# A change to a kernel

A Trainium2 kernel in raw Bass. Each change is traced through the code before it is run; then its result is given, and at the end why.

## The inputs

From the reference program:

~~~python
kernel_name = 'mk_xattn_ffn_d4_seqx_r8_65de11'
~~~

The reference program's inputs, by name, type and shape:

~~~text
x: float32 [2, 256, 512]
ctx_4096: float32 [2, 512, 512]
mask_1x1xSxS2_ff0: float32 [1, 1, 256, 512]
L0_xattn_x1_scale: float32 [1]
L0_xattn_x1_zp: float32 [1]
L0_xattn_x2_scale: float32 [1]
L0_xattn_x2_zp: float32 [1]
L0_ffn_qweight: int32 [8, 512, 16]
L0_ffn_lut4: float32 [512, 16]
L0_ffn_lut8: float32 [512, 256]
L0_ffn_bias: float32 [512]
L1_xattn_Wq_d: float32 [512, 64]
L1_xattn_W_qk: float32 [64, 512]
L1_xattn_Wkv_d: float32 [512, 32]
L1_xattn_Wv_u: float32 [32, 512]
L1_ffn_w_gate: float32 [1376, 512]
L1_ffn_w_up: float32 [1376, 512]
L1_ffn_w_down: float32 [512, 1376]
L1_ffn_s_gate: float32 [1]
L1_ffn_s_up: float32 [1]
L1_ffn_s_down: float32 [1]
L2_xattn_q_proj_w: float32 [4096, 512]
L2_xattn_k_proj_w: float32 [1024, 512]
L2_xattn_v_proj_w: float32 [1024, 512]
L2_xattn_o_proj_w: float32 [512, 4096]
L2_xattn_q_norm_w: float32 [128]
L2_xattn_k_norm_w: float32 [128]
L2_ffn_router_weight: float32 [64, 512]
L2_ffn_router_bias: float32 [64]
L2_ffn_expert_bias: float32 [64, 512]
L3_xattn_conv_w: float32 [1, 2, 7]
L3_xattn_bn_gamma: float32 [1]
L3_xattn_bn_beta: float32 [1]
L3_ffn_Wb: float32 [512, 512]
L3_ffn_bias: float32 [512]
L3_ffn_Wr: float32 [8, 512]
L3_ffn_A: float32 [8, 16, 512]
L3_ffn_Bm: float32 [8, 512, 16]
~~~

## The kernel

This version passes the check below. Parts that the changes do not touch are left out, as marked.

~~~python
from contextlib import ExitStack
import numpy as np
import concourse.bass as bass
from concourse import mybir
F32, BF16, I32, U16, F32R = mybir.dt.float32, mybir.dt.bfloat16, mybir.dt.int32, mybir.dt.uint16, mybir.dt.float32r
ALU = mybir.AluOpType
ACT = mybir.ActivationFunctionType
AX = mybir.AxisListType
P = 128
B, SEQ, D = 2, 256, 512
CTX = 512
TILES = B * SEQ // P
TPB = SEQ // P
KT = D // P
CTILES = B * CTX // P
CPB = CTX // P
EPS = 1e-5
ROUND = 1.5 * 2.0 ** 23
BANKS = 8
class Own:
    def __init__(self, engine, semaphore):
        self.engine, self.semaphore, self.count = engine, semaphore, 0
# ... lines 23 to 25 left out
    def wait(self):
        self.engine.wait_ge(self.semaphore, self.count)
class Core:
    def __init__(self, nc, stack):
        self.nc, self.stack, self.norms, self.turned, self.label = nc, stack, 0, 0, ""
        self.used, self.stale = [], []
        sb = self.sbuf
        self.x = sb("x", [P, TILES, D], F32)
        self.xn = sb("xn", [P, TILES, D], F32)
        self.xnT = sb("xnT", [P, KT, TILES * P], F32)
        self.ctxT = sb("ctxT", [P, KT, B * CTX], F32)
        self.ident = sb("ident", [P, P], F32)
        self.ident16 = sb("ident16", [P, P], BF16)
        self.ones = sb("ones", [P, P], F32)
        self.minus_half = sb("minus_half", [P, 8], F32)
        self.stats = sb("stats", [P, TILES, 6], F32)
        self.meanvar = sb("meanvar", [P, TILES, 2], F32)
        self.varep = sb("varep", [P, TILES], F32)
        self.rstd = sb("rstd", [P, TILES], F32)
        bisection_buffers(self)
        self.bank = [stack.enter_context(nc.psum_tensor(f"bank{i}", [P, 512], F32)) for i in range(BANKS)]
        self.vown = Own(nc.vector, self.keep("vector_own"))
        self.pown = Own(nc.gpsimd, self.keep("gpsimd_own"))
        self.aown = Own(nc.scalar, self.keep("scalar_own"))
        self.variance_ready = self.keep("variance_ready")
        self.rstd_ready = self.keep("rstd_ready")
        self.xn_ready = self.keep("xn_ready")
        self.xnT_in_psum = self.keep("xnT_in_psum")
        self.down_psum = self.keep("down_psum")
        self.last_updated = self.keep("last_updated")
        self.down_scale = self.sbuf("down_scale", [P, TILES], F32)
        self.xnT_ready = self.keep("xnT_ready")
        self.x_loaded = self.keep("x_loaded")
        self.tile_variance = self.keep("tile_variance")
        self.tile_rstd = self.keep("tile_rstd")
        self.tile_xn = self.keep("tile_xn")
        self.tile_norms = 0
        self.ctxT_loaded = self.keep("ctxT_loaded")
    def sbuf(self, name, shape, dtype, stack=None, side="left"):
        return (stack or self.stack).enter_context(self.nc.sbuf_tensor(self.label + name, shape, dtype, side=side))
    def sem(self, name):
        self.used.append(self.nc.alloc_semaphore(name=name))
        return self.used[-1]
# ... lines 69 to 74 left out
    def keep(self, name):
        return self.stack.enter_context(self.nc.semaphore(name))
# ... lines 77 to 79 left out
def after(step, steps=1):
# ... lines 81 to 83 left out
class LoopOwn:
    def __init__(self, engine, semaphore, i, per, base):
        self.engine, self.semaphore, self.i, self.per, self.base, self.count = engine, semaphore, i, per, base, 0
# ... lines 87 to 89 left out
    def wait(self):
        value = self.base + self.count
        self.engine.wait_ge(self.semaphore, value if self.i is None else self.i * self.per + value)
class StepOwn:
    def __init__(self, engine, semaphore, step, per):
        self.engine, self.semaphore, self.step, self.per, self.count = engine, semaphore, step, per, 0
# ... lines 96 to 98 left out
    def wait(self):
        self.engine.wait_ge(self.semaphore, at(self.step, self.per, self.count))
# ... lines 101 to 116 left out
        to, source = k.xn[:, t, :], k.x[:, t, :]
# ... lines 118 to 140 left out
def tile_norms_vector(k, n, ready=None):
    v, own = k.nc.vector, k.vown
# ... lines 143 to 175 left out
def tile_variance_vector(k, t):
    v, own = k.nc.vector, k.vown
# ... lines 178 to 181 left out
    v.tensor_scalar(k.varep[:, t:t + 1], k.meanvar[:, t, 1:2], EPS, None, ALU.add).then_inc(k.tile_variance, 1)
def tile_rows_vector(k, n, t):
    v = k.nc.vector
    v.wait_ge(k.tile_rstd, TILES * n + t + 1)
    v.tensor_scalar(k.xn[:, t, :], k.x[:, t, :], k.meanvar[:, t, 0:1], k.rstd[:, t:t + 1],
                    ALU.subtract, ALU.mult).then_inc(k.tile_xn, 1)
# ... lines 188 to 193 left out
        tile_norm_gpsimd(k, n, t)
INNER = 1376
IT1 = -(-INNER // P)
# ... lines 197 to 209 stand in the diff
        self.sums = small("sums", [P, 3], F32)
        self.bound = small("bound", [P, 2, 3], F32)
# ... lines 212 to 219 stand in the diff
        self.loaded = [k.keep(f"tw_loaded{p}") for p in range(2)]
        self.stored = [k.keep(f"tw_stored{p}") for p in range(2)]
def ternary_of(array, w, f, rows, width, tall):
# ... lines 223 to 225 left out
def ternary_load(k, i, loads_before):
    tw, sp = k.ternary, k.nc.sync
    w, f, rows, width = tw.PIECES[i]
# ... lines 229 to 233 left out
    sp.dma_start(target, source).then_inc(tw.loaded[n % 2], 16)
def ternary_sums_sync(k, first, end):
    tw, sp = k.ternary, k.nc.sync
# ... lines 237 to 241 left out
    tw, sp = k.ternary, k.nc.sync
# ... lines 243 to 245 left out
def ternary_sums_scalar(k, i):
    tw, a = k.ternary, k.nc.scalar
# ... lines 248 to 250 left out
    a.wait_ge(tw.loaded[i % 2], 16 * (i // 2 + 1))
    raw = tw.raw[0:rows, i % 2, 0:width]
    a.activation(raw, raw, ACT.Abs, accum_out=tw.total[0:rows, i:i + 1]).then_inc(tw.summed, 1)
def ternary_sums_vector(k, i):
    tw, v = k.ternary, k.nc.vector
# ... lines 256 to 261 left out
    tw, pe = k.ternary, k.nc.tensor
# ... lines 263 to 265 left out
    tw, v = k.ternary, k.nc.vector
# ... lines 267 to 269 left out
        last = k.vown(v.tensor_reduce(tw.sums[:, w:w + 1], bank[:, tw.FIRST_OF[w]:tw.FIRST_OF[w + 1]], AX.X, ALU.add))
# ... lines 271 to 281 left out
def ternary_round_gpsimd(k):
    tw, g = k.ternary, k.nc.gpsimd
    g.wait_ge(tw.bounds_ready, 1)
    for i, (w, f, rows, width) in enumerate(tw.PIECES):
# ... lines 286 to 289 left out
        raw = tw.raw[0:rows, n % 2, 0:width]
# ... lines 291 to 297 left out
    tw, sp = k.ternary, k.nc.sync
# ... lines 299 to 317 left out
def layer0(k, dram):
    nc, n, m, lw, following = k.nc, k.norms, k.turned, k.latent, k.tile_norms
# ... lines 320 to 330 left out
    with ExitStack() as s:
# ... lines 332 to 361 left out
        WT, C, X, Y, KEYS = k.bank[0:2], k.bank[2:4], k.bank[2:4], k.bank[4:8], (k.bank[1], k.bank[3])
        ROWS = k.bank[0][:, 256:256 + TILES]
        weight_bank = lambda o: (k.bank[0], k.bank[2], k.bank[3], k.bank[2])[o]
        with nc.Block(no_gpsimd_drain=True) as block:
# ... lines 366 to 569 left out
            def _(pe):
# ... lines 571 to 647 left out
                pe.wait_ge(lw.ctx_loaded, 32)
# ... lines 649 to 667 left out
HEADS1, LQ, LKV = 16, D // 8, D // 16
class ContextParts:
    def __init__(self, k, stack):
        self.parts = k.sbuf("context_parts", [P, 2, KT, B * CTX], F32R, stack, side="right")
        self.high, self.low = k.keep("context_high"), k.keep("context_low")
def context_split(k):
    c, g = k.context, k.nc.gpsimd
    for f in range(KT):
        g.tensor_copy(c.parts[:, 0, f, :], k.ctxT[:, f, :]).then_inc(c.high, 1)
        g.wait_ge(c.high, f + 1)
        g.tensor_tensor(c.parts[:, 1, f, :], k.ctxT[:, f, :], c.parts[:, 0, f, :], ALU.subtract).then_inc(c.low, 1)
class LatentWeights:
    def __init__(self, k, stack):
# ... lines 681 to 688 stand in the diff
        self.qk_loaded, self.ctx_loaded, self.wq_loaded, self.wqk_high, self.wqk_low, self.wv_high, self.keys_psum, \
            self.keys_high = (k.keep("l1w_" + x) for x in ("qk_loaded", "ctx_loaded", "wq_loaded", "wqk_high", "wqk_low",
                                                           "wv_high", "keys_psum", "keys_high"))
def latent_loads(k, dram):
    lw, sp = k.latent, k.nc.sync
    sp.dma_start(lw.raw_qk[:, :], dram["wqk8"]).then_inc(lw.qk_loaded, 16)
    sp.dma_start(lw.wkv[:, :, :], dram["wkv4"].rearrange("(f p) c -> p f c", p=P)).then_inc(lw.ctx_loaded, 16)
    sp.dma_start(lw.raw_v[:, :], dram["wv4"]).then_inc(lw.ctx_loaded, 16)
    sp.dma_start(lw.wq[:, :, :], dram["wq2"].rearrange("(f p) c -> p f c", p=P)).then_inc(lw.wq_loaded, 16)
def latent_weights_split(k):
    lw, g = k.latent, k.nc.gpsimd
    g.wait_ge(lw.qk_loaded, 16)
    g.tensor_copy(lw.wqk[:, 0, :], lw.raw_qk[:, :]).then_inc(lw.wqk_high, 1)
    g.wait_ge(lw.wqk_high, 1)
    g.tensor_tensor(lw.wqk[:, 1, :], lw.raw_qk[:, :], lw.wqk[:, 0, :], ALU.subtract).then_inc(lw.wqk_low, 1)
def layer1_attention(k, dram):
    nc, n, m, lw = k.nc, k.tile_norms - 1, k.turned, k.latent
    k.turned += 1
    following = k.tile_norms
# ... lines 708 to 718 left out
    with ExitStack() as s:
# ... lines 720 to 735 left out
        S_ = {x: k.sem(f"l1a_{x}") for x in names}
        S, T, O, Q, X = k.bank[0:3], k.bank[3:5], k.bank[5], k.bank[6], k.bank[7]
        first = k.bank[0:2]
# ... lines 739 to 741 left out
        pair_out = lambda p: (p // (HEADS // 2), slice(p % (HEADS // 2) * 2, p % (HEADS // 2) * 2 + 2))
# ... lines 743 to 747 left out
        with nc.Block(no_gpsimd_drain=True) as block:
            @block.sync
# ... lines 750 to 755 stand in the diff
                context_split(k)
                ternary_round_gpsimd(k)
# ... lines 758 to 760 left out
            def _(pe):
# ... lines 762 to 829 left out
                pe.wait_ge(lw.wq_loaded, 16)
# ... lines 831 to 836 left out
                pe.wait_ge(lw.wqk_low, 1)
# ... lines 838 to 847 left out
                for u in range(UNITS):
# ... lines 849 to 859 left out
                    if u == 10:
                        pe.wait_ge(S_["values_ready"], B * CPB)
# ... lines 862 to 867 stand in the diff
                def value_copy(r):
                    v.wait_ge(S_["values_psum"], r + 1)
                    v.tensor_copy(values[:, r, :], value_bank(r)[:, :]).then_inc(S_["values_ready"], 1)
                def queries_low(p):
# ... lines 872 to 874 left out
                    v.tensor_tensor(now, pair_bank(p)[P // 2:P, :].rearrange("p (h q) -> p h q", h=2), now, ALU.subtract)\
# ... lines 876 to 880 left out
                def divide_mixed(t):
                    v.wait_ge(S_["probs_ready"], HEADS * (t + 1))
                    v.reciprocal(inverse[:, :], sums[:, t, :]).then_inc(S_["inverse_ready"], 1)
                    v.wait_ge(S_["inverse_ready"], t + 1)
                    v.wait_ge(S_["mixed_psum"], t + 1)
                    if t >= 1:
                        v.wait_ge(S_["x_updated"], t)
# ... lines 888 to 891 left out
                def add_mixed(t):
                    v.wait_ge(S_["mixed_ready"], t + 1)
                    v.tensor_tensor(k.x[:, t, :], k.x[:, t, :], mixed[:, :], ALU.add).then_inc(S_["x_updated"], 1)
# ... lines 895 to 921 left out
                for u in range(UNITS):
# ... lines 923 to 932 left out
                    if u % HEADS == 8 and u > HEADS:
                        v.wait_ge(S_["x_updated"], tile(u))
# ... lines 935 to 946 left out
                    if u in (2, 4, 6):
                        ternary_sums_vector(k, len(TernaryWeights.PIECES) - 3 + (2, 4, 6).index(u))
# ... lines 949 to 953 left out
                    if u in COUNT_AT:
                        bisection_count(k, own, counts)
                        counts += 1
# ... lines 957 to 962 stand in the diff
                own.wait()
                v.wait_ge(k.tile_xn, TILES * (following + 1) - 1)
            @block.scalar
            def _(a):
                def queries_high(p):
                    a.wait_ge(S_["queries_psum"], p + 1)
                    b, heads = pair_out(p)
                    a.copy(queriesT[:, b, heads, :], pair_bank(p)[:, :].rearrange("p (h q) -> p h q", h=2))\
                     .then_inc(S_["queries_high"], 1)
                def exponentials(u):
# ... lines 973 to 975 left out
                    a.activation(probs[:, u % 4, :], S[u % 3][:, :], ACT.Exp, bias=negmax[:, tile(u), head(u):head(u) + 1],
                                 accum_out=sums[:, tile(u), head(u):head(u) + 1]).then_inc(S_["probs_ready"], 1)
# ... lines 978 to 985 left out
                def copy_mixed(t):
# ... lines 987 to 989 left out
                    a.copy(mixedT[:, :], O[:, :]).then_inc(S_["mixedT_ready"], 1)
# ... lines 991 to 1002 left out
                for u in range(UNITS):
# ... lines 1004 to 1006 left out
                        copy_turned(u)
                    for p in pairs_at(u):
# ... lines 1009 to 1034 stand in the diff
        gamma = k.sbuf("gamma", [P, TILES], F32, s)
        gammae = k.sbuf("gammae", [P, TILES], F32, s)
        ginv = k.sbuf("ginv", [P, TILES], F32, s)
# ... lines 1038 to 1058 stand in the diff
                k.group_weights.load_kv(0)
                k.group_weights.load_q(0)
            @block.gpsimd
            def _(g):
                k.clear_stale()
                tile_norm_gpsimd(k, n, TILES - 1)
                first_group_split(k)
                for t in range(TPB):
# ... lines 1067 to 1081 stand in the diff
                        rows = P if half == 0 else TAIL
                        source = T[half][:, :].bitcast(BF16).rearrange("p (f c) -> p f c", f=8)
                        if half == 0:
                            a.copy(x8T[:, 0:8, t * P:(t + 1) * P], source).then_inc(x8T_ready, 1)
                        else:
                            k.aown(a.copy(x8T[:, 8:IT - 1, t * P:(t + 1) * P], source[:, 0:IT - 9, :]))
# ... lines 1088 to 1094 stand in the diff
                        a.activation(relu[:, i % 2, 0:c1 - c0], G[i % 2][:, 0:c1 - c0], ACT.Relu,
                                     scale=gate_scale[:, t:t + 1]).then_inc(relu_ready, 1)
                        a.wait_ge(relu_ready, i + 1)
                        if i >= 2:
# ... lines 1099 to 1140 stand in the diff
                    v.wait_ge(gate_ready, i + 1)
                    if t >= 2:
                        v.wait_ge(x8_ready, t - 1)
                    v.scalar_tensor_tensor(inner[:, t % 2, c0:c1], U[i % 2][:, 0:c1 - c0], up_scale[:, t:t + 1],
                                           gate[:, i % 2, 0:c1 - c0], ALU.mult, ALU.mult).then_inc(inner_ready, 1)
                def magnitude(t):
                    v.wait_ge(inner_ready, NC * (t + 1))
# ... lines 1148 to 1153 left out
                    own(v.reciprocal(ginv[:, t:t + 1], gammae[:, t:t + 1]))
# ... lines 1155 to 1157 left out
                def rounded(t):
                    if t >= 2:
                        v.wait_ge(x8T_psum, 2 * (t - 1))
                    v.tensor_scalar(x8[:, t % 2, :], inner[:, t % 2, :], ROUND, ROUND, ALU.add, ALU.subtract).then_inc(x8_ready, 1)
                def update(t):
# ... lines 1163 to 1170 stand in the diff
                    if t + 1 < TILES:
                        inner_chunk(t + 1, 0)
                    own.wait()
                    rounded(t)
                    if t + 1 < TILES:
                        inner_chunk(t + 1, 1)
                    if t >= 2:
                        update(t - 2)
                        v.wait_ge(x_updated, t - 1)
                        tile_variance_vector(k, t - 2)
                    if t + 1 < TILES:
                        inner_chunk(t + 1, 2)
                own.wait()
                for t in range(TPB):
                    tile_rows_vector(k, following, t)
# ... lines 1186 to 1201 stand in the diff
                        rows = P if f < IT - 1 else TAIL
                        half = f // 8
                        if f % 8 == 0 and t >= 1:
                            pe.wait_ge(x8T_ready, 2 * (t - 1) + half + 1)
                        last = pe.transpose(T[half][:, :].bitcast(BF16)[0:rows, f % 8 * P:(f % 8 + 1) * P],
                                            x8[:, t % 2, f * P:f * P + rows], k.ident16[:, :])
# ... lines 1208 to 1214 stand in the diff
                            pe.wait_ge(loaded[c], 32)
                        if i >= 2:
                            pe.wait_ge(relu_ready, i - 1)
# ... lines 1218 to 1225 stand in the diff
                        pe.wait_ge(loaded[NC], 32)
                    if t >= 2:
                        pe.wait_ge(x_updated, t - 1)
                    for f in range(IT):
                        rows = P if f < IT - 1 else TAIL
                        if f % 8 == 0:
                            pe.wait_ge(x8T_ready, 2 * t + f // 8 + 1)
                        last = pe.matmul(O[t % 2][:, :], x8T[0:rows, f, t * P:(t + 1) * P], wd[0:rows, f, :],
# ... lines 1234 to 1242 stand in the diff
                turn8(1)
                gate_up(3)
                down(1)
                turn8(2)
                pe.wait_ge(relu_ready, NC * TILES)
                pe.wait_ge(k.group_weights.kv_low, 1)
                pe.wait_ge(k.context.low, KT)
# ... lines 1250 to 1255 left out
PARTS = ((0, 0), (0, 1), (1, 0))
GROUPS2, HD2, REP2 = 8, 128, 4
# ... lines 1258 to 1264 stand in the diff
        self.wkv = sb("wkv2", [P, 2, KT, 2 * HD2], F32R)
        self.raw_kv = sb("raw_kv", [P, KT, 2 * HD2], F32)
        self.raw_q = sb("raw_qo", [P, KT, GW2], F32)
        self.wq_dram = dram["wqT"].rearrange("(f p) (g c) -> g p f c", p=P, c=GW2)
        self.wkv_dram = dram["wkvT"].rearrange("(f p) (g c) -> g p f c", p=P, c=2 * HD2)
        self.kv_loaded, self.q_loaded, self.kv_high, self.q_high, self.kv_low, self.q_low = (k.keep("l2w_" + x) for x in (
            "kv_loaded", "q_loaded", "kv_high", "q_high", "kv_low", "q_low"))
    def load_kv(self, group):
        self.sp.dma_start(self.raw_kv[:, :, :], self.wkv_dram[group]).then_inc(self.kv_loaded, 16)
    def load_q(self, group):
        self.sp.dma_start(self.raw_q[:, :, :], self.wq_dram[group]).then_inc(self.q_loaded, 16)
# ... lines 1276 to 1281 left out
        last = g.tensor_tensor(gw.wkv[:, 1, f:f + 2], gw.raw_kv[:, f:f + 2, :], gw.wkv[:, 0, f:f + 2], ALU.subtract)
# ... lines 1283 to 1287 left out
        last = g.tensor_tensor(gw.wq[:, 1, f], gw.raw_q[:, f, :], gw.wq[:, 0, f], ALU.subtract)
# ... lines 1289 to 1297 left out
def layer2_attention(k, dram):
# ... lines 1299 to 1303 left out
    CHUNKS = 1 + TPB
# ... lines 1305 to 1314 left out
    with ExitStack() as s:
# ... lines 1316 to 1331 left out
        weights = k.sbuf("norm_weights", [P, 2], F32, s)
# ... lines 1333 to 1344 left out
        S, T, V, R, J = k.bank[0:2], k.bank[2:4], k.bank[4], k.bank[5], k.bank[6:8]
# ... lines 1346 to 1364 left out
        with nc.Block(no_gpsimd_drain=True) as block:
            @block.sync
            def _(sp):
# ... lines 1368 to 1375 left out
                def run(step, last=False):
                    if step[1] % 2 == 1:
                        if not last:
                            sp.wait_ge(gw.kv_low, group(step) + 2)
                            gw.load_kv(group(step) + 2)
                        sp.wait_ge(gw.q_low, group(step) + 2)
                        load_o(group(step))
                        if not last:
                            sp.wait_ge(S_["o_low"], 2 * group(step) + 2)
                            gw.load_q(group(step) + 2)
                    spread_inverse(step)
# ... lines 1387 to 1403 left out
            def _(g):
# ... lines 1405 to 1442 left out
                def run(step, first=False, last=False):
                    following, before = after(step), after(step, -1)
                    odd = step[1] % 2 == 1
                    own = StepOwn(g, S_["gpsimd_steps"], following, 2 * CHUNKS)
                    if not first:
                        scale_heads(before, 0)
                        scale_heads(before, 1)
                    if odd:
                        o_weights_low(step, 0)
                    if not last:
                        norm(following, own, KEYS)
                    if odd:
                        o_weights_low(step, 1)
                    if last:
                        return
                    norm(following, own, 0)
                    if not odd:
                        kv_weights_low(step)
                    norm(following, own, 1)
                    if not odd:
                        q_weights_low(step)
# ... lines 1464 to 1478 left out
            def _(pe):
                def product(out, stationary, moving, half=None):
                    count = len(stationary)
                    tiles = range(count) if half is None else range(count)[half * count // 2:(half + 1) * count // 2]
# ... lines 1483 to 1590 left out
                def run(step, first=False, last=False):
                    following, before = after(step), after(step, -1)
                    for u in range(UNITS):
                        fill(step, u, first, last)
                        turn_probs(step, u)
                        if u + 2 < UNITS:
                            scores(step, u + 2)
                        elif not last:
                            scores(following, u + 2 - UNITS)
                        if u == 0 and not first:
                            mix(before, PAIRS - 1)
                        if u == 2:
                            mix(step, 0)
                        if u == 5:
                            mix(step, 1)
                        if u == 6:
                            mix(step, 2)
                        if not last and u in (4, 5, 6):
                            turn_rows(following, TURNS[u - 4])
# ... lines 1610 to 1645 left out
            def _(a):
                def sum_squares(c, h, source):
                    return a.activation(squares[:, h, :], source, ACT.Square,
                                        accum_out=ssq[:, c, h:h + 1])
# ... lines 1650 to 1700 left out
                def q_weights_high(group, half):
                    if half == 0:
                        a.wait_ge(gw.q_loaded, 16 * group + 16)
                    tiles = slice(half * KT // 2, (half + 1) * KT // 2)
# ... lines 1705 to 1710 left out
                def run(step, first=False, last=False):
                    following, before = after(step), after(step, -1)
                    odd = step[1] % 2 == 1
                    for u in range(UNITS):
                        if u == 1 and not first:
                            copy_mixed(before, PAIRS - 1)
                        if not last:
                            if u in (2, 3):
                                copy_kv(following, u - 2)
                            if u == 4:
                                copy_q(following, 0)
                            if u in (5, 6, 7):
                                rowsT_high(following, TURNS[u - 5])
                            if u == 5:
                                copy_q(following, 1)
                        if u in (3, 6, 7):
                            copy_mixed(step, (3, 6, 7).index(u))
                        if u + 1 < UNITS:
                            exponentials(step, u + 1)
                        elif not last:
                            exponentials(following, 0)
                        probsT_high(step, u)
                        if odd and u == 1:
                            o_weights_high(step)
                        if not odd and u == 4:
                            kv_weights_high(group(step) + 1)
                        if not odd and u in (5, 6):
                            q_weights_high(group(step) + 1, u - 5)
# ... lines 1739 to 1893 left out
def bisection_start_count(k, own, j):
    own.wait()
    for r in (2 * j, 2 * j + 1):
        own(k.nc.vector.tensor_scalar(k.flags[:, r % 2], row_tile(k.ctxT, r), 0.0, 0.0, ALU.is_ge, ALU.add,
                                      accum_out=k.counts[:, r:r + 1]))
# ... lines 1899 to 1928 left out
def choose_piece(k, own, r, piece):
# ... lines 1930 to 1932 left out
    if piece == 0:
        for j in two:
            own(v.tensor_scalar(k.flags[:, j], row[j], limit[:, r + j:r + j + 1], 0.0, ALU.is_gt, ALU.add,
                                accum_out=k.above[:, r + j:r + j + 1]))
# ... lines 1937 to 1966 left out
def tail(k, dram):
# ... lines 1968 to 1975 left out
    with ExitStack() as s:
        sb = lambda name, shape, dtype=F32: k.sbuf(name, shape, dtype, s)
# ... lines 1978 to 1991 left out
        beta = sb("bn_beta", [P, 1])
# ... lines 1993 to 2022 left out
        T = k.bank[0:2]
# ... lines 2024 to 2026 left out
        with nc.Block(no_gpsimd_drain=True) as block:
# ... lines 2028 to 2059 left out
            def _(pe):
# ... lines 2061 to 2101 left out
                for j, (blk, c) in enumerate((blk, c) for blk in (1, 0, 2) for c in range(2)):
                    first, end = max(0, 1 - blk), min(KT, KT + 1 - blk)
# ... lines 2104 to 2151 left out
            def _(v):
# ... lines 2153 to 2192 left out
                for b in range(B):
                    xnT = k.xnT[:, :, b * SEQ:(b + 1) * SEQ]
# ... lines 2195 to 2235 left out
                v.tensor_scalar(z[:, :, :, :], z[:, :, :, :], 0.0, None, ALU.max).then_inc(S_["relu_ready"], 1)
# ... lines 2237 to 2305 left out
            def _(a):
# ... lines 2307 to 2324 left out
                for f in range(KT):
                    a.copy(wb[:, 0, f, :], raw_wb[:, f, :]).then_inc(S_["wb_high"], 1)
                for b in range(B):
                    for branch in range(BRANCHES):
                        a.wait_ge(S_["parts_ready"], 2 * b + branch + 1)
                        for f in range(KT):
                            last = a.activation(gated[:, branch, f, b, :], parts[:, branch, f, b, :], ACT.Copy,
                                                accum_out=features[:, 1, f, branch, b:b + 1])
                        last.then_inc(S_["sums_ready"], 1)
                a.wait_ge(S_["relu_ready"], 1)
# ... lines 2335 to 2348 left out
                a.copy(lowT[:, :], k.bank[6][:, :]).then_inc(S_["lowT_ready"], 1)
def build(nc, dram, out):
    ternary = [nc.dram_tensor(f"ternary{w}", (INNER, D) if w == DOWN else (D, INNER), BF16, kind="Internal").ap()
               for w in range(3)]
    inverse = nc.dram_tensor("inverse_sums", (P, 8), F32, kind="Internal").ap()
    with ExitStack() as stack:
        k = Core(nc, stack)
        k.inverse_dram = inverse
        def run(*layers):
# ... lines 2358 to 2373 stand in the diff
    a = {n: np.ascontiguousarray(v) for n, v in inputs.items()}
    ctx = a.pop("ctx_4096")
    a["ctx"] = ctx
    a["ctxT"] = np.ascontiguousarray(ctx.reshape(B * CTX, D).T)
# ... lines 2378 to 2380 left out
    parameters = np.stack([a.pop("L0_xattn_" + x) for x in ("x1_scale", "x1_zp", "x2_scale", "x2_zp")], axis=1)
    parameters = np.repeat(parameters, P, axis=0)
# ... lines 2383 to 2412 left out
def kernel(**inputs):
# ... lines 2414 to 2418 left out
    arrays, dram = {}, {}
    for name, a in layout({n: _np.asarray(v) for n, v in inputs.items()}).items():
        arrays[f"in_{name}"] = a
        dram[name] = nc.dram_tensor(f"in_{name}", a.shape, _mybir.dt.from_np(a.dtype), kind="ExternalInput").ap()
# ... lines 2423 to 2425 left out
~~~

## The check

Each version is built for the chip and then run in the instruction-level simulator with its race detector on. The run must end, and the outputs must be finite and agree with the reference within bounds. A version can fail by a data race, a semaphore race, a deadlock, NaN or inf, wrong values, a read of memory that it has not written, or a refusal by the build. The simulator fills memory that was never written with NaN and refuses most reads of bytes that still belong to an earlier tile.

## Change 1, to the kernel above

~~~diff
--- before.py
+++ after.py
@@ -197,13 +197,90 @@
 TAIL1 = INNER - (IT1 - 1) * P
 PIECE = 3 * D
 GATE, UP, DOWN = range(3)
+class Carried:
+    CHUNKS = [(c, min(c + 512, INNER)) for c in range(0, INNER, 512)]
+    RAW_QK, RAW, RAW_V = 16 * P, 2 * PIECE, D
+    WEIGHTS, ROUNDED = RAW_QK + RAW + RAW_V, PIECE
+    def __init__(self, k, stack):
+        words = k.sbuf("carried", [P, self.WEIGHTS + self.ROUNDED], F32, stack)
+        self.raw_qk = words[:, 0:self.RAW_QK]
+        self.raw = words[:, self.RAW_QK:self.RAW_QK + self.RAW].rearrange("p (j c) -> p j c", j=2)
+        self.raw_v = words[:, self.RAW_QK + self.RAW:self.WEIGHTS]
+        rounded = words[:, self.WEIGHTS:].bitcast(BF16)
+        self.rounded = rounded.rearrange("p (j c) -> p j c", j=2)
+        weights = words[:, 0:self.WEIGHTS].bitcast(BF16)
+        self.wgu = [weights[:, 2 * KT * c0:2 * KT * c1].rearrange("p (w f c) -> p w f c", w=2, f=KT) for c0, c1 in self.CHUNKS]
+        self.x4 = rounded[:, 0:TILES * D].rearrange("p (t c) -> p t c", t=TILES)
+        self.x4T = rounded[:, TILES * D:TILES * D + TPB * D].rearrange("p (f c) -> p f c", f=KT)
+class Quantised:
+    SQRT7 = float(np.float32(np.sqrt(7.0)))
+    def __init__(self, k):
+        self.beta, self.betae, self.binv, self.gate_scale, self.up_scale = (
+            k.sbuf("x4_" + x, [P, TILES], F32) for x in ("beta", "betae", "binv", "gate_scale", "up_scale"))
+        self.beta_ready, self.x4_ready, self.x4T_psum, self.x4T_ready, self.scales_ready = (
+            k.keep("x4_" + x) for x in ("beta_ready", "ready", "T_psum", "T_ready", "scales_ready"))
+        self.loaded = [k.keep(f"wgu_loaded{c}") for c in range(len(Carried.CHUNKS))]
+def half_tiles(h):
+    return slice(h * TPB, (h + 1) * TPB)
+def x4_loads(k):
+    tw, sp = k.ternary, k.nc.sync
+    for c, (c0, c1) in enumerate(Carried.CHUNKS):
+        for w in (GATE, UP):
+            sp.dma_start(k.carried.wgu[c][:, w], tw.scratch[w].rearrange("(f p) c -> p f c", p=P)[:, :, c0:c1])\
+              .then_inc(k.x4.loaded[c], 16)
+def x4_magnitude_scalar(k, n, t):
+    q, a = k.x4, k.nc.scalar
+    a.wait_ge(k.tile_xn, TILES * n + t + 1)
+    a.activation(k.xnT[:, t, :], k.xn[:, t, :], ACT.Abs, accum_out=q.beta[:, t:t + 1]).then_inc(q.beta_ready, 1)
+def x4_inverse_vector(k, h):
+    q, v, own, half = k.x4, k.nc.vector, k.vown, half_tiles(h)
+    v.wait_ge(q.beta_ready, TPB * (h + 1))
+    own(v.tensor_scalar(q.beta[:, half], q.beta[:, half], 1.0 / D, None, ALU.mult))
+    own.wait()
+    own(v.tensor_scalar(q.betae[:, half], q.beta[:, half], EPS, None, ALU.add))
+    own.wait()
+    own(v.reciprocal(q.binv[:, half], q.betae[:, half]))
+def x4_scaled_vector(k, h):
+    q, v, own = k.x4, k.nc.vector, k.vown
+    own.wait()
+    for t in range(h * TPB, (h + 1) * TPB):
+        own(v.tensor_scalar(k.xn[:, t, :], k.xn[:, t, :], q.SQRT7, q.binv[:, t:t + 1], ALU.mult, ALU.mult))
+def x4_rounded_vector(k, h):
+    v, own = k.nc.vector, k.vown
+    own.wait()
+    for t in range(h * TPB, (h + 1) * TPB):
+        own(v.tensor_scalar(k.xn[:, t, :], k.xn[:, t, :], ROUND, ROUND, ALU.add, ALU.subtract))
+def x4_clipped_vector(k, h):
+    q, v, own = k.x4, k.nc.vector, k.vown
+    own.wait()
+    for t in range(h * TPB, (h + 1) * TPB):
+        v.tensor_scalar(k.carried.x4[:, t, :], k.xn[:, t, :], -8.0, 7.0, ALU.max, ALU.min).then_inc(q.x4_ready, 1)
+def x4_scales_vector(k, h):
+    q, v, own, half, wscale = k.x4, k.nc.vector, k.vown, half_tiles(h), k.ternary.wscale
+    own(v.tensor_scalar(q.betae[:, half], q.beta[:, half], q.SQRT7, 1.0 / q.SQRT7, ALU.mult, ALU.mult))
+    own.wait()
+    own(v.tensor_scalar(q.up_scale[:, half], q.betae[:, half], wscale[:, UP:UP + 1], None, ALU.mult))
+    own(v.tensor_scalar(q.gate_scale[:, half], q.betae[:, half], wscale[:, GATE:GATE + 1], None, ALU.mult))
+    own.wait()
+    v.engine_nop().then_inc(q.scales_ready, 1)
+def x4_turn_tensor(k, t, banks):
+    q, pe = k.x4, k.nc.tensor
+    pe.wait_ge(q.x4_ready, t + 1)
+    for f in range(KT):
+        last = pe.transpose(banks[t % 2][:, 0:256].bitcast(BF16)[:, f * P:(f + 1) * P],
+                            k.carried.x4[:, t, f * P:(f + 1) * P], k.ident16[:, :])
+    last.then_inc(q.x4T_psum, 1)
+def x4_turned_scalar(k, t, banks, out):
+    q, a = k.x4, k.nc.scalar
+    a.wait_ge(q.x4T_psum, t + 1)
+    a.copy(out[:, :, t % 2 * P:(t % 2 + 1) * P],
+           banks[t % 2][:, 0:256].bitcast(BF16).rearrange("p (f c) -> p f c", f=KT)).then_inc(q.x4T_ready, 1)
 class TernaryWeights:
     PIECES = [(GATE, f, P, INNER) for f in range(KT)] + [(UP, f, P, INNER) for f in range(KT)] + \
              [(DOWN, f, P, 3 * D) for f in (0, 3, 6)] + [(DOWN, 9, P, D), (DOWN, 10, TAIL1, D)]
     FIRST_OF = (0, 4, 8, 13)
     SUMMED_EARLY = 8
-    def __init__(self, k, stack, dram, scratch):
-        sb = lambda name, shape, dtype: k.sbuf("tw_" + name, shape, dtype, stack)
+    def __init__(self, k, dram, scratch):
         small = lambda name, shape, dtype: k.sbuf("tw_" + name, shape, dtype)
         self.dram, self.scratch = dram, scratch
         self.total = small("total", [P, len(self.PIECES)], F32)
@@ -212,8 +289,6 @@
         self.winv = small("winv", [P, 3], F32)
         self.wscale = small("wscale", [P, 3], F32)
         self.scales = small("scales", [P, 3], F32)
-        self.raw = sb("raw", [P, 2, PIECE], F32)
-        self.rounded = sb("rounded", [P, 2, PIECE], BF16)
         names = ("scales_loaded", "zeroed", "summed", "total_psum", "totals_taken", "bounds_ready", "rounded_ready")
         self.scales_loaded, self.zeroed, self.summed, self.total_psum, self.totals_taken, self.bounds_ready, \
             self.rounded_ready = (k.keep("tw_" + x) for x in names)
@@ -681,8 +756,7 @@
         sb = lambda name, shape, dtype: k.sbuf("l1_" + name, shape, dtype, stack)
         self.wq = sb("wq", [P, KT, 2 * LQ], F32)
         self.wkv = sb("wkv", [P, KT, P], F32)
-        self.raw_v = sb("raw_v", [P, D], F32)
-        self.raw_qk = sb("raw_qk", [P, HEADS1 * P], F32)
+        self.raw_v, self.raw_qk = k.carried.raw_v, k.carried.raw_qk
         self.wqk = sb("wqk", [P, 2, HEADS1 * P], F32R)
         self.wv = sb("wv", [P, D], F32R)
         self.keysT = sb("keysT", [P, B, CTX], F32R)
@@ -750,6 +824,8 @@
             def _(sp):
                 ternary_sums_sync(k, TernaryWeights.SUMMED_EARLY + 2, len(TernaryWeights.PIECES))
                 ternary_round_sync(k)
+                sp.wait_ge(lw.wqk_low, 1)
+                x4_loads(k)
             @block.gpsimd
             def _(g):
                 k.clear_stale()
@@ -862,6 +938,8 @@
                         ternary_totals_tensor(k, X)
                 mix(UNITS // 4 - 1, range(CPB))
                 turn_mixed(TILES - 1)
+                for t in range(TPB):
+                    x4_turn_tensor(k, t, T)
             @block.vector
             def _(v):
                 own = k.vown
@@ -957,6 +1035,12 @@
                         if counts == 4:
                             bisection_update(k, own)
                 assert counts == 4, counts
+                x4_inverse_vector(k, 0)
+                x4_scaled_vector(k, 0)
+                x4_rounded_vector(k, 0)
+                for p in range(2):
+                    v.wait_ge(k.ternary.stored[p], 16 * ((len(TernaryWeights.PIECES) + p) // 2))
+                x4_clipped_vector(k, 0)
                 divide_mixed(TILES - 1)
                 add_mixed(TILES - 1)
                 v.wait_ge(S_["x_updated"], TILES)
@@ -1009,26 +1093,22 @@
                         queries_high(p)
                     if u % HEADS == 2 and u > HEADS:
                         copy_mixed(tile(u) - 1)
+                for t in range(TPB):
+                    x4_magnitude_scalar(k, following, t)
                 copy_mixed(TILES - 1)
+                for t in range(TPB):
+                    x4_turned_scalar(k, t, T, k.carried.x4T)
 def layer1_ffn(k, dram):
     nc, n, following = k.nc, k.tile_norms - 1, k.tile_norms
     k.tile_norms += 1
     tw = k.ternary
     I, IT, TAIL, wscale = INNER, IT1, TAIL1, tw.wscale
-    CHUNKS = [(c, min(c + 512, I)) for c in range(0, I, 512)]
+    CHUNKS, wgu, q = Carried.CHUNKS, k.carried.wgu, k.x4
     NC = len(CHUNKS)
-    SQRT7 = float(np.float32(np.sqrt(7.0)))
     with ExitStack() as s:
-        wgu = k.sbuf("wgu", [P, 2, KT, I], BF16, s)
         wd = k.sbuf("wd", [P, IT, D], BF16, s)
-        t1 = k.sbuf("t1", [P, TILES, D], F32, s)
-        x4 = k.sbuf("x4", [P, TILES, D], BF16, s)
-        x4T = k.sbuf("x4T", [P, KT, TILES * P], BF16, s)
-        beta = k.sbuf("beta", [P, TILES], F32, s)
-        betae = k.sbuf("betae", [P, TILES], F32, s)
-        binv = k.sbuf("binv", [P, TILES], F32, s)
-        gate_scale = k.sbuf("gate_scale", [P, TILES], F32, s)
-        up_scale = k.sbuf("up_scale", [P, TILES], F32, s)
+        x4T = (k.carried.x4T, k.sbuf("x4T", [P, KT, TPB * P], BF16, s))
+        gate_scale, up_scale = q.gate_scale, q.up_scale
         relu = k.sbuf("relu", [P, 2, 512], F32, s)
         gate = k.sbuf("gate", [P, 2, 512], F32, s)
         inner = k.sbuf("inner", [P, 2, I], F32, s)
@@ -1038,21 +1118,15 @@
         x8 = k.sbuf("x8", [P, 2, I], BF16, s)
         x8T = k.sbuf("x8T", [P, IT, TILES * P], BF16, s)
         down_scale, down_psum = k.down_scale, k.down_psum
-        loaded = [k.sem(f"l1f_loaded_{x}") for x in range(NC)] + [k.sem("l1f_loaded_down")]
-        x4_ready, x4T_psum, x4T_ready, gate_psum, up_psum, relu_ready, gate_ready, inner_ready, x8_ready, x8T_psum, \
-            x8T_ready, x_updated, gate_scale_ready = (k.sem(f"l1f_{x}") for x in (
-                "x4_ready", "x4T_psum", "x4T_ready", "gate_psum", "up_psum", "relu_ready", "gate_ready", "inner_ready",
-                "x8_ready", "x8T_psum", "x8T_ready", "x_updated", "gate_scale_ready"))
-        beta_ready = k.sem("l1f_beta_ready")
-        half = lambda h: slice(h * TPB, (h + 1) * TPB)
+        loaded = q.loaded + [k.sem("l1f_loaded_down")]
+        gate_psum, up_psum, relu_ready, gate_ready, inner_ready, x8_ready, x8T_psum, \
+            x8T_ready, x_updated = (k.sem(f"l1f_{x}") for x in (
+                "gate_psum", "up_psum", "relu_ready", "gate_ready", "inner_ready",
+                "x8_ready", "x8T_psum", "x8T_ready", "x_updated"))
         G, U, T, O = k.bank[0:2], k.bank[2:4], k.bank[4:6], k.bank[6:8]
         with nc.Block(no_gpsimd_drain=True) as block:
             @block.sync
             def _(sp):
-                for c, (c0, c1) in enumerate(CHUNKS):
-                    for w in (GATE, UP):
-                        sp.dma_start(wgu[:, w, :, c0:c1], tw.scratch[w].rearrange("(f p) c -> p f c", p=P)[:, :, c0:c1])\
-                          .then_inc(loaded[c], 16)
                 sp.dma_start(wd[:, 0:IT - 1, :], tw.scratch[DOWN][0:(IT - 1) * P, :].rearrange("(f p) c -> p f c", p=P))\
                   .then_inc(loaded[NC], 16)
                 sp.dma_start(wd[0:TAIL, IT - 1, :], tw.scratch[DOWN][(IT - 1) * P:I, :]).then_inc(loaded[NC], 16)
@@ -1067,15 +1141,7 @@
                     tile_norm_gpsimd(k, following, t)
             @block.scalar
             def _(a):
-                def x4T_copy(t):
-                    a.wait_ge(x4T_psum, t + 1)
-                    a.copy(x4T[:, :, t * P:(t + 1) * P],
-                           T[t % 2][:, 0:256].bitcast(BF16).rearrange("p (f c) -> p f c", f=KT)).then_inc(x4T_ready, 1)
-                for t in range(TILES):
-                    a.wait_ge(k.tile_xn, TILES * n + t + 1)
-                    a.activation(t1[:, t, :], k.xn[:, t, :], ACT.Abs, accum_out=beta[:, t:t + 1]).then_inc(beta_ready, 1)
-                x4T_copy(0)
-                x4T_copy(1)
+                x4_magnitude_scalar(k, n, 2)
                 def x8T_copy(t):
                     for half, (first, last) in enumerate(((0, 8), (8, IT))):
                         a.wait_ge(x8T_psum, 2 * t + half + 1)
@@ -1088,7 +1154,7 @@
                             a.copy(x8T[0:TAIL, IT - 1, t * P:(t + 1) * P], source[0:TAIL, IT - 9, :])\
                              .then_inc(x8T_ready, 1)
                 for t in range(TILES):
-                    a.wait_ge(gate_scale_ready, t // TPB + 1)
+                    a.wait_ge(q.scales_ready, t // TPB + 1)
                     for c, (c0, c1) in enumerate(CHUNKS):
                         i = NC * t + c
                         a.wait_ge(gate_psum, i + 1)
@@ -1099,42 +1165,20 @@
                             a.wait_ge(inner_ready, i - 1)
                         a.activation(gate[:, i % 2, 0:c1 - c0], relu[:, i % 2, 0:c1 - c0], ACT.Square)\
                          .then_inc(gate_ready, 1)
-                    if t == 0:
-                        x4T_copy(2)
-                        x4T_copy(3)
+                        if i == 0:
+                            x4_magnitude_scalar(k, n, 3)
+                    if t == 1:
+                        for later in range(TPB, TILES):
+                            x4_turned_scalar(k, later, T, x4T[1])
                     if t >= 1:
                         x8T_copy(t - 1)
                 x8T_copy(TILES - 1)
             @block.vector
             def _(v):
                 own = k.vown
+                x4_scales_vector(k, 0)
                 tile_variance_vector(k, TILES - 1)
-                def quantise4(h):
-                    v.wait_ge(beta_ready, TPB * (h + 1))
-                    own(v.tensor_scalar(beta[:, half(h)], beta[:, half(h)], 1.0 / D, None, ALU.mult))
-                    own.wait()
-                    own(v.tensor_scalar(betae[:, half(h)], beta[:, half(h)], EPS, None, ALU.add))
-                    own.wait()
-                    own(v.reciprocal(binv[:, half(h)], betae[:, half(h)]))
-                    own.wait()
-                    tiles = range(h * TPB, (h + 1) * TPB)
-                    for t in tiles:
-                        own(v.tensor_scalar(t1[:, t, :], k.xn[:, t, :], SQRT7, binv[:, t:t + 1], ALU.mult, ALU.mult))
-                    own.wait()
-                    for t in tiles:
-                        own(v.tensor_scalar(t1[:, t, :], t1[:, t, :], ROUND, ROUND, ALU.add, ALU.subtract))
-                    own.wait()
-                    for t in tiles:
-                        v.tensor_scalar(x4[:, t, :], t1[:, t, :], -8.0, 7.0, ALU.max, ALU.min).then_inc(x4_ready, 1)
-                    own(v.tensor_scalar(betae[:, half(h)], beta[:, half(h)], SQRT7, 1.0 / SQRT7, ALU.mult, ALU.mult))
-                    own.wait()
-                    own(v.tensor_scalar(up_scale[:, half(h)], betae[:, half(h)], wscale[:, UP:UP + 1], None, ALU.mult))
-                    own(v.tensor_scalar(gate_scale[:, half(h)], betae[:, half(h)], wscale[:, GATE:GATE + 1], None, ALU.mult))
-                    own.wait()
-                    v.engine_nop().then_inc(gate_scale_ready, 1)
-                quantise4(0)
                 tile_rows_vector(k, n, TILES - 1)
-                quantise4(1)
                 def inner_chunk(t, c):
                     i, (c0, c1) = NC * t + c, CHUNKS[c]
                     v.wait_ge(up_psum, i + 1)
@@ -1163,8 +1207,14 @@
                     v.wait_ge(down_psum, t + 1)
                     v.scalar_tensor_tensor(k.x[:, t, :], O[t % 2][:, :], down_scale[:, t:t + 1], k.x[:, t, :],
                                            ALU.mult, ALU.add).then_inc(x_updated, 1)
-                for c in range(NC):
-                    inner_chunk(0, c)
+                inner_chunk(0, 0)
+                x4_inverse_vector(k, 1)
+                x4_scaled_vector(k, 1)
+                inner_chunk(0, 1)
+                x4_rounded_vector(k, 1)
+                x4_clipped_vector(k, 1)
+                inner_chunk(0, 2)
+                x4_scales_vector(k, 1)
                 for t in range(TILES):
                     magnitude(t)
                     scaled(t)
@@ -1186,16 +1236,6 @@
                 v.wait_ge(k.tile_xn, TILES * following + TPB)
             @block.tensor
             def _(pe):
-                def turn4(t):
-                    pe.wait_ge(x4_ready, t + 1)
-                    if t >= 2:
-                        pe.wait_ge(x4T_ready, t - 1)
-                    for f in range(KT):
-                        last = pe.transpose(T[t % 2][:, 0:256].bitcast(BF16)[:, f * P:(f + 1) * P],
-                                            x4[:, t, f * P:(f + 1) * P], k.ident16[:, :])
-                    last.then_inc(x4T_psum, 1)
-                turn4(0)
-                turn4(1)
                 def turn8(t):
                     pe.wait_ge(x8_ready, t + 1)
                     for f in range(IT):
@@ -1208,7 +1248,7 @@
                         if f in (7, IT - 1):
                             last.then_inc(x8T_psum, 1)
                 def gate_up(t):
-                    pe.wait_ge(x4T_ready, t + 1)
+                    pe.wait_ge(q.x4T_ready, t + 1)
                     for c, (c0, c1) in enumerate(CHUNKS):
                         i = NC * t + c
                         if t == 0:
@@ -1218,8 +1258,8 @@
                             pe.wait_ge(inner_ready, i - 1)
                         for w, bank, ready in ((GATE, G, gate_psum), (UP, U, up_psum)):
                             for f in range(KT):
-                                last = pe.matmul(bank[i % 2][:, 0:c1 - c0], x4T[:, f, t * P:(t + 1) * P],
-                                                 wgu[:, w, f, c0:c1], start=f == 0, stop=f == KT - 1)
+                                last = pe.matmul(bank[i % 2][:, 0:c1 - c0], x4T[t // TPB][:, f, t % TPB * P:(t % TPB + 1) * P],
+                                                 wgu[c][:, w, f, :], start=f == 0, stop=f == KT - 1)
                             last.then_inc(ready, 1)
                 def down(t):
                     if t == 0:
@@ -1234,9 +1274,10 @@
                                          start=f == 0, stop=f == IT - 1)
                     last.then_inc(down_psum, 1)
                 gate_up(0)
-                turn4(2)
-                turn4(3)
                 gate_up(1)
+                for t in range(TPB, TILES):
+                    x4_turn_tensor(k, t, T)
+                pe.wait_ge(q.x4T_ready, TILES)
                 turn8(0)
                 gate_up(2)
                 down(0)
@@ -1258,7 +1299,7 @@
 GW2 = REP2 * HD2
 class GroupWeights:
     def __init__(self, k, stack, dram):
-        sb = lambda name, shape, dtype: k.sbuf("l2_" + name, shape, dtype, stack)
+        sb = lambda name, shape, dtype: k.sbuf("l2_" + name, shape, dtype, stack, side="right")
         self.sp = k.nc.sync
         self.ctxT2 = k.context.parts
         self.wq = sb("wq2", [P, 2, KT, GW2], F32R)
@@ -2358,16 +2399,20 @@
             for layer in layers:
                 k.begin(layer)
                 layer(k, dram)
+        k.ternary = TernaryWeights(k, dram, ternary)
+        k.x4 = Quantised(k)
         with ExitStack() as context:
-            with ExitStack() as first:
-                k.ternary = TernaryWeights(k, first, dram, ternary)
-                k.latent = LatentWeights(k, first)
-                run(layer0)
-                k.context = ContextParts(k, context)
-                run(layer1_attention)
-            with ExitStack() as third:
-                k.group_weights = GroupWeights(k, third, dram)
-                run(layer1_ffn, layer2_attention)
+            with ExitStack() as carried:
+                k.carried = Carried(k, carried)
+                k.ternary.raw, k.ternary.rounded = k.carried.raw, k.carried.rounded
+                with ExitStack() as first:
+                    k.latent = LatentWeights(k, first)
+                    run(layer0)
+                    k.context = ContextParts(k, context)
+                    run(layer1_attention)
+                k.group_weights = GroupWeights(k, context, dram)
+                run(layer1_ffn)
+            run(layer2_attention)
         k.out = out
         run(tail)
 def layout(inputs):
~~~

### Trace

1. The diff, in order.
 - `Carried`: one F32 buffer [P, 7168], left side, viewed as raw_qk, raw, raw_v, rounded, wgu, x4 and x4T.
 - `Quantised`: five [P, 4] buffers and eight kept semaphores. The `x4_*` helpers use xn, xnT, beta, binv and two PSUM banks.
 - `TernaryWeights` and `LatentWeights`: lose raw, rounded, raw_v and raw_qk as own buffers.
 - Attention sync: waits `wqk_low`, then six wgu loads.
 - Attention tensor: turns tiles 0 and 1 into T = banks 3, 4.
 - Attention vector: half 0 quantised before `divide_mixed(TILES - 1)`, with `stored` waits.
 - Attention scalar: two magnitudes, then two x4T copies.
 - ffn: loses t1, x4, wgu and the early work. Half 1 is interleaved with chunks, and turns 2, 3 follow `gate_up(1)`.
 - `GroupWeights` moves to the right side. `build` reorders the stacks.

2. Geometry of `Carried`. RAW_QK is 2048 words, RAW 3072, RAW_V 512, so WEIGHTS is 5632; ROUNDED is 1536. As BF16, weights has 11264 elements. wgu chunks take 8*c0 to 8*c1: 0..4096, 4096..8192, 8192..11008, which fits. Rounded has 3072: x4 takes 0..2048, x4T 2048..3072 = 4*256. The rearranges divide evenly: 4096 = 2*4*512, and 2816 = 2*4*352.

3. Does space grow? Before: raw 12288 + rounded 6144 + raw_v 2048 + raw_qk 8192 = 28672 bytes per partition. Now 7168*4 = 28672. `Quantised` adds 80 bytes plus any padding during layer 0 and attention. In the ffn, wgu 22016 + t1 8192 + x4 4096 + x4T 4096 = 38400 becomes 28672 + 2048 = 30720. In layer 2 carried is gone. On the right, context parts go first, then group weights in the same `context` stack, so release is last in, first out. Carried is alone above the small buffers on the left once `first` closes. Growth is tiny.

4. wgu over raw_qk. The reads of raw_qk are `g.tensor_copy(lw.wqk[:, 0, :], lw.raw_qk...)` and the subtract that increments `wqk_low`. Sync executes `sp.wait_ge(lw.wqk_low, 1)`. The subtract follows a wait on `wqk_high`, so both reads are behind it.

5. wgu over raw (elements 4096..10240). The last users are the 13 rounding pieces on gpsimd, each ending in `rounded_ready`, which the store side has to follow. The previous ffn began its sync block directly with loads from `tw.scratch`, and layer 1's sync block printed only sums and round. The Trainium skill's page on DMA says to wait on an earlier DMA's completion semaphore before issuing a dependent one, so the store waits likely belong to `ternary_round_sync`. Its lines are left out; nothing printed contradicts this.

6. wgu chunk 2 over raw_v (10240..11008). Could the wv cast still be reading? Its line is left out, but it signals `wv_high`, and values consume wv with `values_ready` awaited at u == 10. The last sums for the ternary totals come at u = 2, 4, 6; PE then issues the totals, vector sets `bounds_ready`, gpsimd rounds, and sync loads only after that. Rounding follows the totals, and layer 0 already waits `ctx_loaded` 32. The chain is long, and closes unless the totals precede the first value product; they come after it, behind the wait on `values_ready` at u == 10.

7. x4 over rounded. Vector waits `stored[p]` for 16*((13+p)//2): 96 and 112. A piece indexed by i from 0 would give parity 0 seven stores, and 112 on `stored[1]` would hang. The rounding reads `raw[..., n % 2]` with n distinct from i; the first pass consumed 13 loads at index i, so n = 13 + i in the second. Parity 0 then holds 14..24, six pieces, and parity 1 holds 13..25, seven. The counts 96 and 112 fit that. Whether `stored` is indexed by n is on left-out lines. x4T is written after `x4T_psum`, hence after `x4_ready`, hence after these waits.

8. Attention half 0. Scalar waits `tile_xn` TILES*following + 1, then + 2, before its magnitudes; `beta_ready` reaches 2. Vector waits 2 = TPB*(0+1), so its reads and in-place writes of xn follow both the row writes and scalar's read. Own waits separate scaled, rounded and clipped. Does scalar's Abs into `k.xnT[:, t, :]` hit PE reads? Those feed the queries, and scalar waited `queries_psum` for all pairs before the loop ended.

9. Could this hang? Scalar's magnitudes precede `copy_mixed(3)` and need only tiles 0 and 1, normalised before vector's tail, since no rows call stands in the printed tail. Vector needs beta and the stores; the stores need gpsimd and sync, which depend on `bounds_ready` from inside the loop. Neither needs `divide_mixed(3)`.

10. PE into T. Banks 3, 4 were last read by scalar and vector for probabilities and early pieces. `mix(UNITS // 4 - 1, ...)` uses the copied last probabilities, so it stands behind the reads of T. The turns also wait `x4_ready` 1 and 2. Width 256 words = 4*128 BF16, contiguous and even, as the skill's PSUM page requires. Tile 0 uses bank 3 and tile 1 bank 4, so no reuse.

11. ffn first trips. Vector runs `x4_scales_vector(k, 0)`: beta was completed in attention, `scales_ready` 1. Scalar does magnitude 2, waits scales 1, and does i = 0, then magnitude 3, which needs `tile_xn` of tile 3, given by `tile_rows_vector` earlier on vector. Vector does chunk i = 0, then waits `beta_ready` 4. PE at i = 2 needs `inner_ready` 1, available before that wait. No circle. The same `beta_ready` wait orders vector's row write of tile 3 before its in-place scaling.

12. Middle trip. Vector's x4_ready reaches 4 before chunk i = 2 and `scales_ready` 2 after it. PE runs i = 3..5, needing `inner_ready` up to 4; vector does i = 3, rounds tile 0, then i = 4. PE turns 2 and 3 into banks 4 and 5, then waits `x4T_ready` 4. Scalar, after i = 5, copies both, then enters `x8T_copy(0)`. `turn8(0)` reuses banks 4, 5 only behind that wait. `gate_up(2)` reads `x4T[1]` columns 0..128, tile 3 columns 128..256, matching `t % TPB`.

13. Last trips. `loaded[c]` gets two DMAs, and the wait is 32. At t = 2 scalar waits scales 2. The following norm writes xn[0..1] on vector long after the half 0 clip. Group-weight loads go to the right side, away from the wgu loads still in flight over the block boundary, and those semaphores are kept, outside the clearing.

14. Forecast: the riskiest new access is the wgu load over raw, raw_v and raw_qk; `ternary_round_sync`, the bounds chain and `sp.wait_ge(lw.wqk_low, 1)` close it as far as the lines show. The store counts rest on n = 13 + i, which fits. No certain fault was met, so a pass is expected.

Verdict before the run: it passes the check (chance of passing: 80 in 100).

### Result

The version passed the check. It also gave the right result on a Trainium2 chip.

## Why change 1 passed

A near version failed with a data race:

~~~text
RaceCondition: Single-core race (core 0)
WRITE(carried) without proper synchronization with prior op READ(carried) that updates tw_stored0 to 96, but this WRITE only waited on tw_stored0 >= 80. The prior op is SDMA packets on HWDGE queue of SP (qSPDynamicHW) engines 0,1,2,3,4,5,6,7,8,9,10,11,12,13,14,15 (#50 on engine 0).
Prior Instruction I-738 :  SP DMACopy wait:S[tw_rounded_ready]>=12 out=[dt.bfloat16@ternary2_set+589824:[[512, 128], [1, 512]]] in=[dt.bfloat16@carried_set+11264:[[14336, 128], [1, 512]]] queue=qSPDynamicHW mode=Copy oob_is_err=True cce_op=AluOpType.bypass single_packet=False ant_dge_precooked=True  update:S[tw_stored0]+=16
[cut]
~~~

From that version to this one:

~~~diff
--- before.py
+++ after.py
@@ -1039,4 +1039,6 @@
                 x4_scaled_vector(k, 0)
                 x4_rounded_vector(k, 0)
+                for p in range(2):
+                    v.wait_ge(k.ternary.stored[p], 16 * ((len(TernaryWeights.PIECES) + p) // 2))
                 x4_clipped_vector(k, 0)
                 divide_mixed(TILES - 1)
~~~

The easiest place to break is `x4_clipped_vector(k, 0)`. It writes `k.carried.x4`, which is the start of `rounded`, while SP may still be storing rounded ternary pieces from those bytes. The waits on `k.ternary.stored[p]` close it: 16 * (13 // 2) = 96 and 16 * (14 // 2) = 112, six and seven stores.

The near version lacks only these waits. Its message names the read by `I-738`, starting at `carried_set+11264`, which is 2 * `WEIGHTS`, with 512 elements per partition. That is exactly where `x4[:, 0, :]` lies. The destination `ternary2_set+589824` is row 1152 of DOWN, piece (DOWN, 9), the twelfth, matching `tw_rounded_ready` >= 12. It raises `tw_stored0` to 96, while the write was ordered only behind 80. The writer is not printed; the tile 0 clip is likely. That one store was therefore unordered.

The rule is in the Trainium skill's DMA page, and the message fits it: a transfer is known to be done once its full semaphore increment has arrived. In the kernel before the change, x4 was a separate buffer of `layer1_ffn`, first written in the block after the stores. The chip run of the passing version gave the right result; the near version on a chip is not run.

The trace in hindsight. The forecast was right. Step 7 decided it: waits of 96 and 112 before the first x4 write, with n = 13 + i. The message confirms that count, since the twelfth piece has n = 24 and is the sixth store on `stored[0]`, giving 96. Step 14 put the greatest risk on the wgu loads, whereas the near version's reported race lies in the `rounded` bytes, which wgu never covers. Steps 5 and 6 rested on the left-out `ternary_round_sync` and wv cast; step 9 on left-out norm calls. The pass shows that the checker found no race or hang there, without printing the lines that ensure it.

To carry over. When a buffer is laid over a staging buffer that DMAs still read, check that the new engine writer is ordered, by its own wait or through a chain of waits, behind the final count of each store semaphore whose slot it overwrites, counted by slot parity from the true starting index.
